# State-space layer, softmax attention and mixture-of-experts feed-forward, all semaphore-ordered

A Trainium2 kernel in raw Bass, and a series of changes to it. Each change is traced through the code, then its result is given.

The printed functions hold a state-space and QKV phase, an attention phase and an expert phase, each a block whose engines run their own instruction streams and are ordered by semaphores. Attention treats 16 groups of four heads, with a software pipeline whose steps 1 to 12 sit in a loop that is unrolled by two. In step c PE computes the 32 score tiles of group c into banks 0 to 3, ACT exponentiates them into the three-deep `probs` ring, and PE accumulates `probs` times `v_pad` in banks 6 and 7, five tiles behind. Between these PE fills "strips" in banks 4 and 5, in the order given by `plan`: "a" strips whose row maxima DVE takes for later groups, an "m" transpose of the negated maxima, and "o" transposes of the previous group's output, which ACT has copied to `o_sb`. `strip_filled`, `strip_read`, `scores_ready`, `probs_ready`, `pv_done`, `o_copied` and the load semaphores carry the order by running counts.

## The inputs

The reference program's inputs, by name, type and shape:

~~~text
L0_attn_u: float32 [4, 1024, 128]
L0_attn_in_proj_w: float32 [800, 128]
L0_attn_conv_w: float32 [512, 4]
L0_attn_conv_b: float32 [512]
L0_attn_dt_bias: float32 [32]
L0_attn_A_log: float32 [32]
L0_attn_ln_w: float32 [256]
L0_attn_out_proj_w: float32 [128, 256]
L0_ffn_ln1_w: float32 [128]
L0_ffn_ln2_w: float32 [128]
L0_ffn_wq: float32 [128, 128]
L0_ffn_wk: float32 [128, 128]
L0_ffn_wv: float32 [128, 128]
L0_ffn_wo: float32 [128, 128]
L0_ffn_gate_w: float32 [8, 128]
L0_ffn_w1: float32 [8, 256, 128]
L0_ffn_w2: float32 [8, 128, 256]
L0_ffn_w3: float32 [8, 256, 128]
L0_c: float32 [4, 128]
L0_wmod: float32 [128, 768]
~~~

## The kernel

This version passes the check below. Parts that the changes do not touch are left out, as marked.

~~~python
from contextlib import ExitStack
import concourse.bass as bass
from concourse import mybir
F32 = mybir.dt.float32
BF16 = mybir.dt.bfloat16
U32 = mybir.dt.uint32
ALU = mybir.AluOpType
ACT = mybir.ActivationFunctionType
AXX = mybir.AxisListType.X
P = 128
B, L, D = 4, 1024, 128
NT = L // P
TILES = B * NT
NH, HP, DI, DS = 32, 8, 256, 128
PROJ = 2 * DI + 2 * DS + NH
TAPS = 4
AH, AD = 16, 8
HG = AH // 4
NE, FF = 8, 256
LN_EPS, RMS_EPS = 1e-5, 1e-5
GATE_MIN = 0.25
SCALE = float(AD) ** -0.5
LN_EXP_SET = "natural_log_exp_and_others"
Z0, XBC0, DT0 = 0, DI, 2 * DI + 2 * DS
BLOCKS = (2, 3, 0, 1)
Q_PART = (0, 1, 0, 2, 0, 1)
K_PART = (0, 0, 1, 0, 2, 1)
STACK = 8
MAX_ROW = 6
class Steps:
    def __init__(self, engine, order, base):
        self.engine, self.order, self.base, self.n = engine, order, base, 0
    def add(self, instruction):
        self.n += 1
        instruction.then_inc(self.order, 1)
    def settle(self):
        self.engine.wait_ge(self.order, self.base + self.n)
def spread(ap, n):
    return ap.unsqueeze(2).to_broadcast([ap.shape[0], ap.shape[1], n])
def repeat(ap, n):
    return ap.unsqueeze(1).to_broadcast([ap.shape[0], n, ap.shape[1]])
def state_space_and_qkv(nc, w, keep, scratch):
    ctx = ExitStack()
    with ctx:
        def sb(name, shape, dt=F32):
            return ctx.enter_context(nc.sbuf_tensor(name, shape, dt))
        def sem(name):
            return ctx.enter_context(nc.semaphore(name))
        NQ = B * NH // 4
        PER_B = NH // 4
        RING = 4
        TURN_AT, ROWS_AT, INPUTS_AT = 4, 5, 6
        STATE_AT, SCALE_AT, YOFF_AT, ADD_AT = 4, 5, 6, 7
        COPY_AT, BACK_AT, Y_AT, STATS_AT = 1, 2, 3, 4
# ... lines 55 to 76 left out
        bank = ctx.enter_context(nc.psum_tensor("bank_a", [P, 8, 512], F32))
# ... lines 78 to 264 left out
        MOD_LOADED, LOADED, SEG_LOADED = 16 * len(mod_loads), 16 * len(loads), 16 * len(seg_loads)
        block = ctx.enter_context(nc.Block())
        @block.sync
        def _(sp):
            for dst, src in mod_loads:
                sp.dma_start(dst, src).then_inc(mod_loaded, 16)
            for b in range(B):
                sp.dma_start(x_all[:, b * NT:(b + 1) * NT, :], xd[:, b * NT:(b + 1) * NT, :]).then_inc(x_loaded, 16)
            for dst, src in loads:
                sp.dma_start(dst, src).then_inc(loaded, 16)
            for dst, src in seg_loads:
                sp.dma_start(dst, src).then_inc(seg_loaded, 16)
            for b in range(B):
                sp.dma_start(q_stack[:, b, MAX_ROW:, :], w["q_pad"]).then_inc(pads_stored, 16)
                sp.dma_start(k_stack[:, b, MAX_ROW:, :], w["k_pad"]).then_inc(pads_stored, 16)
            def build_segments(u, b):
                wait(sp, diff_ready, NQ * u - NQ + PER_B * (b + 1))
                sp.sem_inc(sp_turn, 1)
                sp.wait_ge(parts_ready, u + 1)
                sp.sem_inc(sp_turn, 1)
                for k in range(3):
                    heads = cs_part[NH * b:NH * (b + 1), k, :]
                    sp.dma_start(seg_rhs[3 * NH + k:3 * NH + k + 1, b, :], heads).then_inc(seg_built[b], 16)
                    sp.dma_start(seg_lhs[NH * k:NH * (k + 1), b, :], heads).then_inc(seg_built[b], 16)
            def store_qkv(v):
                sp.wait_ge(split_ready, v + 1)
                sp.sem_inc(sp_turn, 1)
                tokens = bass.ds(v * P, P)
                for c in range(MAX_ROW):
                    sp.dma_start(q_stack[:, :, c, tokens],
                                 qk_part[:, Q_PART[c], 0, :].rearrange("p (b s) -> p b s", b=B)).then_inc(qk_stored, 16)
                    sp.dma_start(k_stack[:, :, c, tokens],
                                 qk_part[:, K_PART[c], 1, :].rearrange("p (b s) -> p b s", b=B)).then_inc(qk_stored, 16)
                sp.wait_ge(v_copied, v + 1)
                sp.sem_inc(sp_turn, 1)
                sp.dma_start(v_scr[:, :, :, v, :],
                             v_rows[:].rearrange("p b (g c) -> p b g c", g=HG)).then_inc(v_stored, 16)
            run(sp, None,
                [(31, store_qkv)],
                [(13, lambda u: build_segments(u, 0)), (15, lambda u: build_segments(u, 1)),
                 (22, lambda u: build_segments(u, 2)), (30, lambda u: build_segments(u, 3))])
            sp.wait_ge(qk_stored, 16 * 2 * MAX_ROW * NT)
            sp.wait_ge(v_stored, 16 * NT)
            sp.wait_ge(pads_stored, 16 * 2 * B)
        @block.scalar
        def _(act):
            A = nc.scalar.activation
# ... lines 312 to 335 left out
            def copy_yT(t, b):
                act.wait_ge(ydiag_ready, NQ * t + PER_B * (b + 1))
                wait(act, yback_ready, B * t + b)
                nc.scalar.copy(y_rowsT[:], bank[:, 3, 0:DI]).then_inc(yT_copied, 1)
            def core(t, k):
                if k == 30 or (k == 0 and isinstance(t, int) and t == 0):
                    nc.scalar.preload_act_table_set(LN_EXP_SET)
                exponential(t, k)
                if k % PER_B == ROWS_AT and k // PER_B + 1 < B:
                    copy_rows(t, k // PER_B + 1)
                if k % PER_B == COPY_AT and k > PER_B:
                    copy_yT(t, k // PER_B - 1)
            def modulate(u):
# ... lines 349 to 363 left out
            def channels(j):
                def copy(u):
                    wait(act, halo_ready, u)
                    act.wait_ge(xbc_ready, 4 * u + j + 1)
                    nc.scalar.copy(pre[:, BLOCKS[j], :, TAPS - 1:],
                                   bank[:, j % 2, :].rearrange("p (b s) -> p b s", b=B)).then_inc(pre_ready, 1)
                return copy
            def keep_z(k):
                def copy(u):
                    wait(act, z_copied, u)
                    act.wait_ge(z_ready, 2 * u + k + 1)
                    nc.scalar.copy(z_new[:, 2 * k:2 * k + 2, :], bank[:, 1 - k, :]).then_inc(z_kept, 1)
                return copy
            def silus(u):
                act.wait_ge(z_kept, 2 * u + 2)
# ... lines 379 to 388 left out
            def copy_gT(k):
                def copy(v):
                    act.wait_ge(gT_ready, 2 * v + k + 1)
                    nc.scalar.copy(yT[:, 2 * k:2 * k + 2, :, :].rearrange("p b k s -> p (b k s)"),
                                   bank[:, k, :]).then_inc(yT_ready, 1)
                return copy
            def rstd_of_h2(v):
                act.wait_ge(stat2_ready, v + 1)
# ... lines 397 to 417 left out
            def copy_k(v):
                act.wait_ge(qk_ready, 2 * v + 2)
                nc.scalar.copy(qk[:, 1, :], bank[:, 1, :]).then_inc(qk_copied, 1)
                act.wait_ge(qk_copied, 2 * v + 2)
                nc.scalar.copy(qk_part[:, 0, :, :], qk[:]).then_inc(part0_ready, 1)
            def second_part(v):
                act.wait_ge(rest_ready, v + 1)
                nc.scalar.copy(qk_part[:, 1, :, :], qk_rest[:]).then_inc(part1_ready, 1)
            def copy_v(v):
                wait(act, v_stored, 16 * v)
                act.wait_ge(vrow_ready, v + 1)
                nc.scalar.copy(v_rows[:].rearrange("p b c -> p (b c)"), bank[:, 0, :]).then_inc(v_copied, 1)
            run(act, core,
                [(1, lambda v: copy_yT(v, B - 1)), (5, rstd_of_y), (10, copy_gT(0)), (12, copy_gT(1)), (17, rstd_of_h2),
# ... lines 432 to 436 left out
        def _(pool):
            G = nc.gpsimd
# ... lines 439 to 456 left out
            def core(t, k):
                b = k // PER_B
                if k % PER_B == INPUTS_AT and b + 1 < B:
                    inputs_by_dt(t, b + 1)
                if k % PER_B == SCALE_AT:
# ... lines 462 to 501 left out
        def _(dve):
            V = nc.vector
# ... lines 504 to 526 left out
            def as_heads(ap):
                return ap.rearrange("p (h c) -> p h c", h=NH)
# ... lines 529 to 553 left out
            def core(t, k):
# ... lines 555 to 558 left out
                if k % PER_B == ADD_AT:
                    add_state(t, b)
                if k % PER_B == Y_AT and b:
                    add_y(t, b - 1)
                if k % PER_B == STATS_AT and b:
                    y_stats(t, b - 1)
            def normalise_x(u):
# ... lines 566 to 570 left out
            LEAD_STEPS = 9
# ... lines 572 to 613 left out
            def tap(j, k):
                def one(u):
                    for jj in (j, j + 1):
                        n = BLOCKS[jj]
                        taps = pre[:, n, :, k:k + P]
                        if k == 0:
                            dve.wait_ge(pre_ready, 4 * u + jj + 1)
                            wait(dve, xc_ready, 4 * u)
                            V.tensor_scalar(conv[:, n, :, :], taps, conv_w[:, n, 0:1], conv_b[:, n:n + 1],
                                            ALU.mult, ALU.add).then_inc(tap_done, 1)
                        else:
                            dve.wait_ge(tap_done, 12 * u + 6 * (j // 2) + 2 * (k - 1) + (jj - j) + 1)
                            V.scalar_tensor_tensor(out=conv[:, n, :, :], in0=taps, scalar=conv_w[:, n, k:k + 1],
                                                   in1=conv[:, n, :, :], op0=ALU.mult, op1=ALU.add
                                                   ).then_inc(tap_done if k < TAPS - 1 else conv_ready, 1)
                return one
            def make_gates(u):
                if not (isinstance(u, int) and u == 0):
                    return
                dve.wait_ge(mod_read, 1)
# ... lines 634 to 658 left out
            def keep_halo(u):
                V.tensor_copy(pre[:, :, :, 0:TAPS - 1], pre[:, :, :, P:P + TAPS - 1]).then_inc(halo_ready, 1)
            def end_y(v):
                add_y(v, B - 1)
# ... lines 663 to 714 left out
        def _(pe):
            MM, TR = nc.tensor.matmul, nc.tensor.transpose
# ... lines 717 to 725 left out
            def difference(t, k):
                b, q = k // PER_B, k % PER_B
                wait(pe, seg_ready, NQ * t + k - 1)
                if q == 0 and isinstance(t, int) and t == 0:
                    pe.wait_ge(seg_loaded, SEG_LOADED)
                if q == 0:
# ... lines 732 to 737 left out
            def diagonal(t, k):
# ... lines 739 to 742 left out
                pe.wait_ge(mix_ready, NQ * t + k + 1)
                half, r = q // 4, q % 4
                for j in range(4):
                    last = MM(bank[32 * j:32 * j + 32, 3, half * P:(half + 1) * P],
                              x_pad[:, b % 2, 4 * half + j, 32 * r:32 * r + 32], mix[:, k % RING, j, :],
                              start=(r == 0), stop=(r == 3))
                last.then_inc(ydiag_ready, 1)
# ... lines 750 to 769 left out
            def core(t, k):
# ... lines 771 to 774 left out
                b = k // PER_B
                if k % PER_B == TURN_AT and b + 1 < B:
                    turn(t, b + 1)
                if k % PER_B == STATE_AT:
                    use_state(t, b)
                if k % PER_B == BACK_AT and b:
                    turn_back(t, b - 1)
            def turn_xn(u):
# ... lines 783 to 815 left out
            def project_z(k):
                def project(u):
                    if k == 0:
                        pe.wait_ge(decays_ready, u + 1)
                    else:
                        pe.wait_ge(parts_ready, u + 1)
                        wait(pe, x1_ready, u - 1)
# ... lines 823 to 827 left out
            def turn_g(k):
                def turn_half(v):
                    if isinstance(v, int) and v + 2 >= NT:
                        pe.wait_ge(v_copied, v)
                        pe.wait_ge(qk_copied, 2 * v)
                    else:
                        pe.wait_ge(pre_ready, 4 * v + 11 + k)
                    for b in (2 * k, 2 * k + 1):
# ... lines 836 to 841 left out
            def project_out(v):
                pe.wait_ge(gates_ready, 1)
                if not isinstance(v, int) or v + 2 < NT:
                    pe.wait_ge(parts_ready, v + 3)
                for b in range(B):
# ... lines 847 to 852 left out
            def turn_n2(v):
                pe.wait_ge(z_kept, 2 * NT if isinstance(v, int) and v + 2 >= NT else 2 * v + 6)
                pe.wait_ge(n2_ready, v + 1)
                for b in range(B):
# ... lines 857 to 868 left out
            def end_diagonal(v):
                diagonal(v, NQ - 1)
            run(pe, core,
                [(0, end_diagonal), (2, lambda v: turn_back(v, B - 1)), (9, turn_g(0)), (10, turn_g(1)),
                 (13, project_out), (23, turn_n2), (25, project_qk), (27, project_v)],
                [(2, turn_xn), (4, project_dt), (5, project_channels(0)), (6, project_channels(1)),
                 (7, project_channels(2)), (8, project_channels(3)), (11, sum_to), (13, sum_all), (14, project_z(0)), (15, project_z(1)),
                 (30, lambda u: turn(u, 0)), (30, lambda u: difference(u, 0)), (31, lambda u: difference(u, 1))])
def attention(nc, w, keep, scratch):
    ctx = ExitStack()
    with ctx:
        def sb(name, shape, dt=F32):
            return ctx.enter_context(nc.sbuf_tensor(name, shape, dt))
        def sem(name):
            return ctx.enter_context(nc.semaphore(name))
        GROUPS = B * HG
        KT = NT
        PER = 4 * KT
        TILES_A = 2 * PER
        AHEAD = 16
        O_AT = 10
        STRIPS = TILES_A + 3
        RING = 3
        QUARTER = L // 4
        bank = ctx.enter_context(nc.psum_tensor("bank_c", [P, 8, 512], F32))
        attn, ident = keep["attn_all"], keep["ident"]
        ka = sb("ka", [P, 2, 2, L], BF16)
        qa = sb("qa", [P, 2, 4, L], BF16)
        qb = sb("qb", [P, 2, 2, L], BF16)
        kb = sb("kb", [P, 2, 4, L], BF16)
        v_in = sb("v_in", [P, 2, KT, 4, AD])
        v_pad = sb("v_pad", [P, 2, KT, 4, 32])
        probs = sb("probs", [P, RING, 4, L])
        row_max = sb("row_max", [P, 2, 2, PER])
        neg_max = sb("neg_max", [P, 2, PER])
        max_part = sb("max_part", [PER, 3, P], BF16)
        max_rest = sb("max_rest", [PER, P])
        o_sb = sb("o_sb", [P, L])
        inv = sb("inv", [P, 2, 16])
        a_loaded = [sem(f"a_loaded{i}") for i in range(2)]
        b_loaded = [sem(f"b_loaded{i}") for i in range(2)]
        v_loaded = [sem(f"v_loaded{i}") for i in range(2)]
        qa_zeroed = sem("qa_zeroed")
        kb_zeroed = sem("kb_zeroed")
        max_placed = sem("max_placed")
        ones_ready = sem("ones_ready")
        v_ready = sem("v_padded")
        experts_loaded = sem("experts_loaded")
        strip_filled = sem("strip_filled")
        strip_read = sem("strip_read")
        maxT_wanted = sem("maxT_wanted")
        max_split = sem("max_split")
        scores_ready = sem("scores_ready")
        probs_ready = sem("probs_ready")
        pv_done = sem("pv_done")
        o_copied = sem("o_copied")
        inv_ready = sem("inv_ready")
        dve_order = sem("dve_order_c")
        sp_turn = sem("sp_turn_c")
        pool_turn = sem("pool_turn_c")
        q_d = scratch["q"].rearrange("b (g j i) d c s -> (b g) (i d c) j s", g=HG, j=2)
        k_d = scratch["k"].rearrange("b (g j i) d c s -> (b g) (i d c) j s", g=HG, j=2)
        q_one = scratch["q"].rearrange("b (g j i) d c s -> (b g) i (d c) j s", g=HG, j=2)
        k_one = scratch["k"].rearrange("b (g j i) d c s -> (b g) i (d c) j s", g=HG, j=2)
        v_d = scratch["v"].rearrange("b g p t (h d) -> (b g) p t h d", h=4)
        def plan(i, c):
            g = c if i is None else None
            if g == -1:
                strips = [("a", 0, j) for j in range(TILES_A)] + [("m", 0, 0)]
            else:
                strips = [("a", c + 1, j) for j in range(AHEAD, TILES_A)] + [("m", c + 1, 0)]
                if g == GROUPS - 1:
                    strips = []
                if g != 0:
                    strips[O_AT if strips else 0:O_AT if strips else 0] = [("o", c - 1, 0), ("o", c - 1, 1)]
            if g is None or g < GROUPS - 2:
                strips += [("a", c + 2, j) for j in range(AHEAD)]
            return strips
        LOOPS = (GROUPS - 4) // 2
        counts = {-1: 0, 0: TILES_A + 1 + AHEAD}
        counts[1] = counts[0] + STRIPS - 2
        for g in range(2, GROUPS + 1):
            counts[g] = counts[g - 1] + len(plan(None, g - 1))
        assert counts[3] - counts[1] == 2 * STRIPS
        def before(i, c):
            if i is None:
                return counts[c]
            return counts[1] + (2 * i + c - 1) * STRIPS
        def group(i, c):
            return c if i is None else 2 * i + c
        def slot_round(i, c):
            return c // 2 if i is None else i + c // 2
        def steps(engine, step):
            step(None, 0)
            with engine.Fori(0, LOOPS) as i:
                step(i, 1)
                step(i, 2)
            for g in range(GROUPS - 3, GROUPS):
                step(None, g)
        def strip_bank(i, c, n):
            return 5 - n % 6 if i is None and c == -1 else 4 + n % 2
        block = ctx.enter_context(nc.Block())
        @block.sync
        def _(sp):
            def load_a(i, c):
                sp.dma_start(ka[:, c % 2, :, :], k_d[group(i, c)]).then_inc(a_loaded[c % 2], 16)
                for odd in range(2):
                    sp.dma_start(qa[64 * odd:64 * odd + 64, c % 2, odd::2, :],
                                 q_one[group(i, c), odd]).then_inc(a_loaded[c % 2], 16)
            def load_b(i, c):
                sp.dma_start(qb[:, c % 2, :, :], q_d[group(i, c)]).then_inc(b_loaded[c % 2], 16)
                for odd in range(2):
                    sp.dma_start(kb[64 * odd:64 * odd + 64, c % 2, odd::2, :],
                                 k_one[group(i, c), odd]).then_inc(b_loaded[c % 2], 16)
                sp.dma_start(v_in[:, c % 2, :, :, :], v_d[group(i, c)]).then_inc(v_loaded[c % 2], 16)
            def place_max(i, c):
                sp.wait_ge(max_split, group(i, c) + 1)
                sp.wait_ge(b_loaded[c % 2], 48 * (slot_round(i, c) + 1))
                sp.sem_inc(sp_turn, 1)
                for h in range(4):
                    for k in range(3):
                        row = 64 * (h % 2) + STACK * k + MAX_ROW
                        sp.dma_start(qb[row:row + 1, c % 2, h // 2, :],
                                     max_part[KT * h:KT * (h + 1), k, :]).then_inc(max_placed, 16)
            sp.wait_ge(qa_zeroed, 2)
            load_a(None, 0)
            load_a(None, 1)
            sp.wait_ge(kb_zeroed, 2)
            load_b(None, 0)
            place_max(None, 0)
            def step(i, c):
                g = c if i is None else None
                if g is None or g + 2 < GROUPS:
                    sp.wait_ge(strip_read, before(i, c))
                    sp.sem_inc(sp_turn, 1)
                    load_a(i, c + 2)
                if g is None or g + 1 < GROUPS:
                    if g != 0:
                        sp.wait_ge(pv_done, KT * group(i, c))
                        sp.sem_inc(sp_turn, 1)
                    load_b(i, c + 1)
                    place_max(i, c + 1)
            expert_loads = [(keep["wo"][:], w["wo_T"]), (keep["rms2_col"][:], w["ln2_col"]),
                            (keep["router"][:], w["gate_w_T"]),
                            (keep["expert_no"][:], w["expert_no"].partition_broadcast(P)),
                            (keep["w1"][:], w["w1_T"]), (keep["w3"][:], w["w3_T"]), (keep["w2"][:], w["w2_T"])]
            for dst, src in expert_loads:
                sp.dma_start(dst, src).then_inc(experts_loaded, 16)
            steps(sp, step)
            sp.wait_ge(experts_loaded, 16 * len(expert_loads))
            sp.wait_ge(max_placed, 16 * 12 * GROUPS)
        @block.gpsimd
        def _(pool):
            for slot in range(2):
                nc.gpsimd.memset(kb[:, slot, :, :], 0.0).then_inc(kb_zeroed, 1)
            nc.gpsimd.memset(v_pad[:], 1.0).then_inc(ones_ready, 1)
            pool.wait_ge(ones_ready, 1)
            def pad(i, c):
                pool.wait_ge(v_loaded[c % 2], 16 * (slot_round(i, c) + 1))
                pool.sem_inc(pool_turn, 1)
                nc.gpsimd.tensor_copy(v_pad[:, c % 2, :, :, 0:AD], v_in[:, c % 2, :, :, :]).then_inc(v_ready, 1)
            def step(i, c):
                if i is None and c == GROUPS - 1:
                    return
                if i is not None or c > 0:
                    pool.wait_ge(pv_done, KT * group(i, c))
                    pool.sem_inc(pool_turn, 1)
                pad(i, c + 1)
            pad(None, 0)
            steps(pool, step)
        @block.scalar
        def _(act):
            def step(i, c):
                for n in range(PER):
                    kt, h = n // 4, n % 4
                    act.wait_ge(scores_ready, group(i, c) * PER + n + 1)
                    used = kt - (1 if kt < KT % RING else RING - 1)
                    if i is not None or group(i, c) * KT + used > 0:
                        act.wait_ge(pv_done, group(i, c) * KT + used)
                    nc.scalar.activation(probs[:, kt % RING, h, :],
                                         bank[:, 2 * (n % 2):2 * (n % 2) + 2, :].rearrange("p a s -> p (a s)"),
                                         ACT.Exp).then_inc(probs_ready, 1)
                    if n == 4 and (i is not None or c > 0):
                        copy_o(i, c - 1)
            def copy_o(i, c):
                act.wait_ge(pv_done, KT * (group(i, c) + 1))
                nc.scalar.copy(o_sb[:], bank[:, 6:8, :].rearrange("p a s -> p (a s)")).then_inc(o_copied, 1)
            steps(act, step)
            copy_o(None, GROUPS - 1)
        @block.tensor
        def _(pe):
            MM, TR = nc.tensor.matmul, nc.tensor.transpose
            def fill(i, c, n, strip, wait):
                kind, of, j = strip
                if wait is not None:
                    pe.wait_ge(strip_read, wait)
                to = bank[:, strip_bank(i, c, n), :]
                if kind == "a":
                    if j in (0, AHEAD):
                        pe.wait_ge(a_loaded[of % 2], 48 * (slot_round(i, of) + 1))
                    h, qt, half = j // (2 * KT), j // 2 % KT, j % 2
                    last = MM(to, qa[:, of % 2, h, qt * P:(qt + 1) * P],
                              ka[:, of % 2, h // 2, half * 512:(half + 1) * 512], start=True, stop=True)
                elif kind == "m":
                    pe.wait_ge(maxT_wanted, group(i, of) + 1)
                    last = TR(to[0:PER, 0:P], neg_max[:, of % 2, :], ident[:])
                else:
                    pe.wait_ge(o_copied, group(i, of) + 1)
                    for k in range(4):
                        last = TR(to[:, k * P:(k + 1) * P], o_sb[:, (4 * j + k) * P:(4 * j + k + 1) * P], ident[:])
                last.then_inc(strip_filled, 1)
            def fills(i, c):
                base, out = before(i, c), []
                for n, strip in enumerate(plan(i, c)):
                    if i is None and c == -1:
                        need = n - 5 if n > 5 else None
                    else:
                        need = base + n - (1 if n else 0)
                    out.append((i, c, n, strip, need))
                return out
            def scores(i, c, n):
                kt, h = n // 4, n % 4
                if n == 0 and i is None and c == 0:
                    pe.wait_ge(strip_read, counts[0])
                if n == 0:
                    pe.wait_ge(b_loaded[c % 2], 48 * (slot_round(i, c) + 1))
                    pe.wait_ge(max_placed, 16 * 12 * (group(i, c) + 1))
                if i is not None or c > 0 or n >= 2:
                    pe.wait_ge(probs_ready, group(i, c) * PER + n - 1)
                for half in range(2):
                    last = MM(bank[:, 2 * (n % 2) + half, :], kb[:, c % 2, h, kt * P:(kt + 1) * P],
                              qb[:, c % 2, h // 2, half * 512:(half + 1) * 512], start=True, stop=True)
                last.then_inc(scores_ready, 1)
            def with_v(i, c, kt, quarter):
                if quarter == 0:
                    pe.wait_ge(probs_ready, group(i, c) * PER + 4 * kt + 4)
                if kt == 0 and quarter == 0:
                    pe.wait_ge(v_ready, group(i, c) + 1)
                    if i is not None or c > 0:
                        pe.wait_ge(o_copied, group(i, c))
                for h in range(4):
                    at = quarter % 2 * QUARTER
                    last = MM(bank[32 * h:32 * h + 32, 6 + quarter // 2, at:at + QUARTER], v_pad[:, c % 2, kt, h, :],
                              probs[:, kt % RING, h, quarter * QUARTER:(quarter + 1) * QUARTER],
                              start=(kt == 0 and quarter % 2 == 0), stop=(kt == KT - 1 and quarter % 2 == 1))
                if quarter == 3:
                    last.then_inc(pv_done, 1)
            for f in fills(None, -1):
                fill(*f)
            def step(i, c):
                todo = fills(i, c)
                g = c if i is None else None
                def fill_to(end, n):
                    while todo and todo[0][2] < end and not (todo[0][3][0] == "o" and n < 5):
                        fill(*todo.pop(0))
                for n in range(PER):
                    scores(i, c, n)
                    fill_to((2 * n + 1) * STRIPS // (2 * PER), n)
                    if n >= 5:
                        with_v(i, c, (n - 5) // 4, (n - 5) % 4)
                    elif g != 0:
                        with_v(i, c - 1, (n - 5) // 4 + KT, (n - 5) % 4)
                    fill_to((n + 1) * STRIPS // PER, n)
                assert not todo
            steps(pe, step)
            for n in range(5):
                with_v(None, GROUPS - 1, (n - 5) // 4 + KT, (n - 5) % 4)
            n = len(plan(None, GROUPS - 1))
            for half in range(2):
                fill(None, GROUPS - 1, half, ("o", GROUPS - 1, half), counts[GROUPS])
        @block.vector
        def _(dve):
            V = nc.vector
            def read(i, c, n, strip, at):
                kind, of, j = strip
                slot = of % 2
                dve.wait_ge(strip_filled, at + n + 1)
                frm = bank[:, strip_bank(i, c, n), :]
                if kind == "a":
                    V.tensor_reduce(row_max[:, slot, j % 2, j // 2:j // 2 + 1], frm, AXX, ALU.max).then_inc(strip_read, 1)
                elif kind == "m":
                    parts, rest = max_part, max_rest
                    order = 3 * group(i, of)
                    if i is not None or of > 0:
                        dve.wait_ge(max_placed, 16 * 12 * group(i, of))
                    V.tensor_copy(parts[:, 0, :], frm[0:PER, 0:P]).then_inc(dve_order, 1)
                    dve.wait_ge(dve_order, order + 2)
                    V.tensor_tensor(rest[:], frm[0:PER, 0:P], parts[:, 0, :], ALU.subtract).then_inc(strip_read, 1)
                    dve.wait_ge(strip_read, at + n + 1)
                    V.tensor_copy(parts[:, 1, :], rest[:]).then_inc(dve_order, 1)
                    dve.wait_ge(dve_order, order + 3)
                    V.tensor_tensor(parts[:, 2, :], rest[:], parts[:, 1, :], ALU.subtract).then_inc(max_split, 1)
                else:
                    outs = frm.rearrange("p (t h e) -> p t h e", t=4, h=4)
                    V.reciprocal(inv[:, j, :].rearrange("p (t h) -> p t h", t=4), outs[:, :, :, AD]).then_inc(inv_ready, 1)
                    dve.wait_ge(inv_ready, 2 * group(i, of) + j + 1)
                    g = group(i, of)
                    V.tensor_tensor(attn_g[:, bass.ds(g * KT * 4 * AD + j * 4 * 4 * AD, 4 * 4 * AD)]
                                    .rearrange("p (t h d) -> p t h d", t=4, h=4),
                                    outs[:, :, :, 0:AD],
                                    inv[:, j, :].rearrange("p (t h) -> p t h", t=4).unsqueeze(3)
                                    .to_broadcast([P, 4, 4, AD]), ALU.mult).then_inc(strip_read, 1)
            def combine(i, of, at, n):
                dve.wait_ge(strip_read, at + n)
                V.tensor_tensor(neg_max[:, of % 2, :], row_max[:, of % 2, 0, :], row_max[:, of % 2, 1, :],
                                ALU.max).then_inc(dve_order, 1)
                dve.wait_ge(dve_order, 3 * group(i, of) + 1)
                V.tensor_scalar(neg_max[:, of % 2, :], neg_max[:, of % 2, :], -1.0, None, ALU.mult).then_inc(maxT_wanted, 1)
            def step(i, c):
                at = before(i, c)
                strips = plan(i, c)
                for n, strip in enumerate(strips):
                    if strip[0] == "m":
                        combine(i, strip[1], at, n)
                    read(i, c, n, strip, at)
            attn_g = attn[:].rearrange("p n d -> p (n d)")
            for slot in range(2):
                V.memset(qa[:, slot, :, :], 0.0).then_inc(qa_zeroed, 1)
            step(None, -1)
            steps(dve, step)
            for half in range(2):
                read(None, GROUPS - 1, half, ("o", GROUPS - 1, half), counts[GROUPS])
def experts_and_out(nc, keep, out):
    ctx = ExitStack()
    with ctx:
        def sb(name, shape, dt=F32):
            return ctx.enter_context(nc.sbuf_tensor(name, shape, dt))
        def sem(name):
            return ctx.enter_context(nc.semaphore(name))
        bank = ctx.enter_context(nc.psum_tensor("bank_d", [P, 8, 512], F32))
        x1_all = keep["x_all"][:].rearrange("p (b t) d -> p b t d", b=B)
        h2_all = keep["h2_all"][:].rearrange("p (b t) d -> p b t d", b=B)
        attn = keep["attn_all"][:].rearrange("p n d -> p (n d)").rearrange("p (b g t c) -> p b g t c", b=B, g=HG, t=NT)
        gate_rows, ident = keep["gate_rows"], keep["ident"]
        KB = FF // P
        AT = (0, 1, 3, 4)
# ... lines 1205 to 1260 left out
        def steps(engine, lead_up, main):
            for part in lead_up(0):
                part()
            with engine.Fori(0, NT - 1) as t:
                main(t, lead_up(t + 1))
            main(NT - 1, None)
        block = ctx.enter_context(nc.Block())
        @block.sync
        def _(sp):
            with sp.Fori(0, NT) as t:
                sp.wait_ge(result_ready, t + 1)
                sp.sem_inc(sp_turn, 1)
                sp.dma_start(out_rows[t], result[:]).then_inc(stored, 16)
            sp.wait_ge(stored, 16 * (NT + 1))
        @block.tensor
        def _(pe):
            MM, TR = nc.tensor.matmul, nc.tensor.transpose
            def lead_up(t):
                def turn_attention():
                    pe.wait_ge(attn_taken, t + 1)
                    for b in range(B):
                        last = TR(bank[:, 0, b * P:(b + 1) * P], a_rows[:, b, :], ident[:])
                    last.then_inc(aT_ready, 1)
                def project():
                    pe.wait_ge(aT_copied, t + 1)
                    for b in range(B):
                        last = MM(bank[:, 1, b * D:(b + 1) * D], aT[:, b, :], wo[:], start=True, stop=True)
                    last.then_inc(o_ready, 1)
                def turn_norm():
                    pe.wait_ge(n3_ready, t + 1)
                    for b in range(B):
                        last = TR(bank[:, 0, b * P:(b + 1) * P], n3[:, b, :], ident[:])
                    last.then_inc(n3T_ready, 1)
                def route():
                    pe.wait_ge(next_ready, t + 1)
                    for b in range(B):
                        last = MM(bank[:, 1, b * NE:(b + 1) * NE], n3T_next[:, b, :], router[:], start=True, stop=True)
                    last.then_inc(logits_ready, 1)
                return [turn_attention, project, turn_norm, route]
            def main(t, parts):
                def up(e):
                    for k in range(KB):
                        n = e * KB + k
                        pe.wait_ge(hidden_ready, t * NE * KB + n - 1 + 2)
                        for m, ws in enumerate((w1, w3)):
                            last = MM(bank[:, 2 + 2 * m + n % 2, :], ws[:, e, k * P:(k + 1) * P],
                                      n3T[:].rearrange("p b s -> p (b s)"), start=True, stop=True)
                            last.then_inc(up_ready, 1)
                def down(e):
                    pe.wait_ge(hidden_ready, t * NE * KB + (e + 1) * KB + 2)
                    pe.wait_ge(added, t * NE + e - 1 + 2)
                    for b in range(B):
                        for k in range(KB):
                            last = MM(bank[:, 6 + e % 2, b * D:(b + 1) * D], hidden[:, e % 2, k, b * P:(b + 1) * P],
                                      w2[:, e, k, :], start=(k == 0), stop=(k == KB - 1))
                    last.then_inc(down_ready, 1)
                pe.wait_ge(n3T_set, t + 1)
                for e in range(NE):
                    up(e)
                    if e:
                        down(e - 1)
                    if parts and e in AT:
                        parts[AT.index(e)]()
                down(NE - 1)
            steps(pe, lead_up, main)
        @block.scalar
        def _(act):
            A = nc.scalar.activation
            def lead_up(t):
                def take_attention():
                    for b in range(B):
                        last = nc.scalar.copy(a_rows[:, b, :].rearrange("p (g c) -> p g c", g=HG), attn[:, b, :, t, :])
                    last.then_inc(attn_taken, 1)
                def copy_turned():
                    act.wait_ge(aT_ready, t + 1)
                    nc.scalar.copy(aT[:].rearrange("p b s -> p (b s)"), bank[:, 0, :]).then_inc(aT_copied, 1)
                def root():
                    act.wait_ge(h3_ready, t + 1)
                    for b in range(B):
                        last = A(squares[:, b, :], h3_next[:, b, :], ACT.Square, accum_out=sumsq[:, b:b + 1])
                    last.then_inc(act_order, 1)
                    act.wait_ge(act_order, t * 2 + 1)
                    A(rms[:], sumsq[:], ACT.Ln, scale=1.0 / D, bias=eps[:]).then_inc(act_order, 1)
                    act.wait_ge(act_order, t * 2 + 2)
                    A(rms[:], rms[:], ACT.Exp, scale=-0.5).then_inc(rms_ready, 1)
                def scale_turned():
                    act.wait_ge(n3T_ready, t + 1)
                    A(n3T_next[:].rearrange("p b s -> p (b s)"), bank[:, 0, :], ACT.Copy,
                      scale=rms2_col[:, 0:1]).then_inc(next_ready, 1)
                def exp_gap():
                    act.wait_ge(gap_ready, t + 1)
                    A(second[:], gap[:], ACT.Exp).then_inc(second_ready, 1)
                return [take_attention, copy_turned, root, scale_turned, exp_gap]
            def main(t, parts):
                act.wait_ge(next_ready, t + 1)
                act.wait_ge(silu_ready, t * NE * KB + 1)
                nc.scalar.copy(n3T[:], n3T_next[:]).then_inc(n3T_set, 1)
                if parts:
                    parts[0]()
                for e in range(NE):
                    for k in range(KB):
                        n = e * KB + k
                        act.wait_ge(up_ready, 2 * (t * NE * KB + n + 1))
                        act.wait_ge(hidden_ready, t * NE * KB + n - 1 + 2)
                        A(silu[:, n % 2, :], bank[:, 2 + n % 2, :], ACT.Silu).then_inc(silu_ready, 1)
                    if parts and e in (0, 2, 3, 5):
                        parts[{0: 1, 2: 2, 3: 3, 5: 4}[e]]()
            act.sem_inc(silu_ready, 1)
            act.wait_ge(eps_ready, 1)
            steps(act, lead_up, main)
        @block.vector
        def _(dve):
            V = nc.vector
# ... lines 1374 to 1376 left out
            LEAD_STEPS = 8
# ... lines 1378 to 1418 left out
            def main(t, parts):
# ... lines 1420 to 1433 left out
                for e in range(NE):
# ... lines 1435 to 1439 left out
                    if e:
                        add(e - 1)
                    if parts and e in (1, 2, 5, 6):
                        parts[{1: 0, 2: 1, 5: 2, 6: 3}[e]]()
                add(NE - 1)
# ... lines 1445 to 1451 left out
def program(nc, w, out):
    with ExitStack() as ctx:
        def sb(name, shape, dt=F32):
            return ctx.enter_context(nc.sbuf_tensor(name, shape, dt))
# ... lines 1456 to 1461 left out
        scratch = {
            "q": nc.dram_tensor("q_stack", (B, AH, AD, STACK, L), BF16, kind="Internal").ap(),
            "k": nc.dram_tensor("k_stack", (B, AH, AD, STACK, L), BF16, kind="Internal").ap(),
            "v": nc.dram_tensor("v_groups", (B, HG, P, NT, 4 * AD), F32, kind="Internal").ap(),
# ... lines 1466 to 1473 left out
def kernel(**inputs):
# ... lines 1475 to 1481 left out
    def put(name, a):
        laid[name] = _np.ascontiguousarray(a)
# ... lines 1484 to 1498 left out
    put("w2_T", _np.asarray(inputs["L0_ffn_w2"]).reshape(NE, D, FF // P, P).transpose(3, 0, 2, 1))
    at = _np.arange(P)
    put("ident", _np.eye(P, dtype=_np.float32))
    put("ident_h", _np.eye(P, dtype=bf16))
    put("tri", _np.stack([at[:, None] <= at[None], at[:, None] > at[None],
                          _np.ones((P, P), bool)]).astype(_np.float32))
    put("neg_mask", _np.where(at[None] < at[:, None], -3e38, 0.0).astype(bf16))
    put("ones_h", _np.ones((3, B * P), bf16))
    put("expert_no", _np.arange(NE, dtype=_np.float32))
    put("neg_delta", _np.tile(_np.repeat(-_np.eye(NH), P, axis=1), (3, 1)).astype(bf16))
    pad = _np.zeros((AH, AD, STACK - MAX_ROW, L), bf16)
    put("q_pad", pad.reshape(P, STACK - MAX_ROW, L))
    pad = pad.copy()
    pad[:, 0:3, 0] = 1
    put("k_pad", pad.reshape(P, STACK - MAX_ROW, L))
    nc = _bacc.Bacc("TRN2", target_bir_lowering=False, num_devices=1)
    w = {k: nc.dram_tensor(f"in_{k}", a.shape, _mybir.dt.from_np(a.dtype), kind="ExternalInput").ap()
         for k, a in laid.items()}
    out = nc.dram_tensor("out_x", (B, L, D), F32, kind="ExternalOutput").ap()
# ... lines 1518 to 1521 left out
~~~

## The check

Each version is built for the chip and then run in the instruction-level simulator with its race detector on. The run must end, and the outputs must be finite and agree with the reference within bounds. A version can fail by a data race (a PSUM bank conflict among them), a semaphore race, a deadlock, NaN or inf, wrong values, a read of memory that it has not written, or a refusal by the build. The simulator fills memory that was never written with NaN and refuses most reads of bytes that still belong to an earlier tile.

## Change 1, to the kernel above

~~~diff
--- before.py
+++ after.py
@@ -885,8 +885,8 @@
         KT = NT
         PER = 4 * KT
         TILES_A = 2 * PER
-        AHEAD = 16
-        O_AT = 10
+        AHEAD = 20
+        O_AT = 12
         STRIPS = TILES_A + 3
         RING = 3
         QUARTER = L // 4
@@ -1073,7 +1073,7 @@
                     pe.wait_ge(maxT_wanted, group(i, of) + 1)
                     last = TR(to[0:PER, 0:P], neg_max[:, of % 2, :], ident[:])
                 else:
-                    pe.wait_ge(o_copied, group(i, of) + 1)
+                    pe.wait_ge(o_copied, 2 * group(i, of) + j + 1)
                     for k in range(4):
                         last = TR(to[:, k * P:(k + 1) * P], o_sb[:, (4 * j + k) * P:(4 * j + k + 1) * P], ident[:])
                 last.then_inc(strip_filled, 1)
~~~

The change raises AHEAD from 16 to 20 and O_AT from 10 to 12, and makes the "o" branch of fill wait for o_copied to reach 2 * group(i, of) + j + 1. Two things are to be checked: whether the plan, counts and a_loaded waits stay consistent with the new AHEAD and O_AT, and whether copy_o's increments of o_copied can reach each awaited value before PE must proceed.

`STRIPS = TILES_A + 3` is 67 whatever `AHEAD` is. A middle step's `plan` lists 44 "a" strips of group c + 1 (j = 20 to 63), one "m", two "o" at indices 12 and 13, and 20 "a" strips of group c + 2, again 67. `counts` is built from `AHEAD` and `plan`, and `if j in (0, AHEAD):` puts the `a_loaded` wait on the first strip of each part. This place holds.

`copy_o` is one copy per group with `.then_inc(o_copied, 1)`, reached once per step from step 1 on, after `n == 4`. In step 1 the "o" strips belong to group 0 and wait for 1 and 2. Group 0's copy gives 1, so PE passes index 12 at n = 6. Then `fill_to` with end 7 * 67 // 32 = 14 takes index 13, which waits for 2.

The second increment is group 1's copy, in step 2. Before it ACT needs n = 7 of step 1, that is `scores_ready` at 32 + 8 = 40. PE has issued n = 0 to 6, giving 39, and the next `scores` stands behind its own wait. PE and ACT wait for each other.

Verdict: it deadlocks.

Result: the version deadlocked.

~~~text
DeadlockException: Deadlock detected!
simulate(): machine quiescent with 14 timeline(s) still parked — deadlock:
  Core 0: PE waits for ACT, ACT waits for PE.
  The program has branches, so an instruction said to be still to come may never run.
  Core 0: PE is stuck at I-5495 (Matmult, kernel.py:1078): o_copied (Sem215) is 1 and must be >= 2. ACT I-4194 (TensorCopy, kernel.py:1055) adds 1 on each pass of its loop, and ACT is stuck in that loop at I-4208; 5 more instructions would add to it.
  Core 0: ACT is stuck at I-4208 (EventSemaphore, just before kernel.py:1048): scores_ready (Sem212) is 39 and must be >= 40. PE I-5359 (Matmult, kernel.py:1099) adds 1 on each pass of its loop, and PE is stuck in that loop at I-5495; 159 more instructions would add to it.
[cut]
~~~

## Change 2, to the kernel above

~~~diff
--- before.py
+++ after.py
@@ -1073,7 +1073,7 @@
                     pe.wait_ge(maxT_wanted, group(i, of) + 1)
                     last = TR(to[0:PER, 0:P], neg_max[:, of % 2, :], ident[:])
                 else:
-                    pe.wait_ge(o_copied, group(i, of) + 1)
+                    pe.wait_ge(o_copied, 2 * group(i, of) + j + 1)
                     for k in range(4):
                         last = TR(to[:, k * P:(k + 1) * P], o_sb[:, (4 * j + k) * P:(4 * j + k + 1) * P], ident[:])
                 last.then_inc(strip_filled, 1)
~~~

The change makes the "o" branch of fill wait for o_copied to reach 2 * group(i, of) + j + 1 instead of group(i, of) + 1. Two things are to be checked: whether copy_o raises o_copied to each awaited value without needing work that PE issues after that wait, and whether with_v's own wait on o_copied uses the same count per group.

From step 1 on ACT calls `copy_o(i, c - 1)` once per step, after `n == 4`, and the call ends in a single `.then_inc(o_copied, 1)` for all 1024 columns of `o_sb`. In step 1 the "o" strips are of group 0, so the new wait asks for 1 at j = 0 and 2 at j = 1. Their indices are 10 and 11. At n = 5 the first `fill_to` ends at 11 * 67 // 64 = 11 and takes index 10; group 0's copy supplies the 1, because PE issued quarter 3 of kt 7 at n = 4. The second `fill_to` ends at 6 * 67 // 32 = 12 and takes index 11, which waits for 2.

Only group 1's copy adds the second 1, in step 2. ACT must first pass n = 6 of step 1, which needs `scores_ready` at 32 + 7 = 39. PE has issued n = 0 to 5, so it stands at 38, and `scores` for n = 6 is behind the blocked transpose.

`with_v` still waits for `group(i, c)`, one count per group, which is 1 in step 1 and was met. The two lines count differently, and PE and ACT deadlock at the second "o" strip.

Verdict: it deadlocks.

Result: the version deadlocked.

~~~text
DeadlockException: Deadlock detected!
simulate(): machine quiescent with 14 timeline(s) still parked — deadlock:
  Core 0: PE waits for ACT, ACT waits for PE.
  The program has branches, so an instruction said to be still to come may never run.
  Core 0: PE is stuck at I-5470 (Matmult, kernel.py:1078): o_copied (Sem215) is 1 and must be >= 2. ACT I-4194 (TensorCopy, kernel.py:1055) adds 1 on each pass of its loop, and ACT is stuck in that loop at I-4203; 5 more instructions would add to it.
  Core 0: ACT is stuck at I-4203 (EventSemaphore, just before kernel.py:1048): scores_ready (Sem212) is 38 and must be >= 39. PE I-5351 (Matmult, kernel.py:1099) adds 1 on each pass of its loop, and PE is stuck in that loop at I-5470; 159 more instructions would add to it.
[cut]
~~~

## Change 3, to the kernel above

~~~diff
--- before.py
+++ after.py
@@ -885,8 +885,8 @@
         KT = NT
         PER = 4 * KT
         TILES_A = 2 * PER
-        AHEAD = 16
-        O_AT = 10
+        AHEAD = 20
+        O_AT = 12
         STRIPS = TILES_A + 3
         RING = 3
         QUARTER = L // 4
@@ -921,6 +921,7 @@
         scores_ready = sem("scores_ready")
         probs_ready = sem("probs_ready")
         pv_done = sem("pv_done")
+        first_half_done = sem("first_half_done")
         o_copied = sem("o_copied")
         inv_ready = sem("inv_ready")
         dve_order = sem("dve_order_c")
@@ -942,7 +943,8 @@
                 if g != 0:
                     strips[O_AT if strips else 0:O_AT if strips else 0] = [("o", c - 1, 0), ("o", c - 1, 1)]
             if g is None or g < GROUPS - 2:
-                strips += [("a", c + 2, j) for j in range(AHEAD)]
+                ahead = [("a", c + 2, j) for j in range(AHEAD)]
+                strips = strips[:-1] + ahead[:2] + strips[-1:] + ahead[2:]
             return strips
         LOOPS = (GROUPS - 4) // 2
         counts = {-1: 0, 0: TILES_A + 1 + AHEAD}
@@ -1048,13 +1050,17 @@
                     nc.scalar.activation(probs[:, kt % RING, h, :],
                                          bank[:, 2 * (n % 2):2 * (n % 2) + 2, :].rearrange("p a s -> p (a s)"),
                                          ACT.Exp).then_inc(probs_ready, 1)
-                    if n == 4 and (i is not None or c > 0):
-                        copy_o(i, c - 1)
-            def copy_o(i, c):
-                act.wait_ge(pv_done, KT * (group(i, c) + 1))
-                nc.scalar.copy(o_sb[:], bank[:, 6:8, :].rearrange("p a s -> p (a s)")).then_inc(o_copied, 1)
+                    if n in (3, 4) and (i is not None or c > 0):
+                        copy_o(i, c - 1, n - 3)
+            def copy_o(i, c, half):
+                if half == 0:
+                    act.wait_ge(first_half_done, group(i, c) + 1)
+                else:
+                    act.wait_ge(pv_done, KT * (group(i, c) + 1))
+                nc.scalar.copy(o_sb[:, half * 512:(half + 1) * 512], bank[:, 6 + half, :]).then_inc(o_copied, 1)
             steps(act, step)
-            copy_o(None, GROUPS - 1)
+            copy_o(None, GROUPS - 1, 0)
+            copy_o(None, GROUPS - 1, 1)
         @block.tensor
         def _(pe):
             MM, TR = nc.tensor.matmul, nc.tensor.transpose
@@ -1073,7 +1079,7 @@
                     pe.wait_ge(maxT_wanted, group(i, of) + 1)
                     last = TR(to[0:PER, 0:P], neg_max[:, of % 2, :], ident[:])
                 else:
-                    pe.wait_ge(o_copied, group(i, of) + 1)
+                    pe.wait_ge(o_copied, 2 * group(i, of) + j + 1)
                     for k in range(4):
                         last = TR(to[:, k * P:(k + 1) * P], o_sb[:, (4 * j + k) * P:(4 * j + k + 1) * P], ident[:])
                 last.then_inc(strip_filled, 1)
@@ -1104,13 +1110,15 @@
                     pe.wait_ge(probs_ready, group(i, c) * PER + 4 * kt + 4)
                 if kt == 0 and quarter == 0:
                     pe.wait_ge(v_ready, group(i, c) + 1)
-                    if i is not None or c > 0:
-                        pe.wait_ge(o_copied, group(i, c))
+                if kt == 0 and quarter % 2 == 0 and (i is not None or c > 0):
+                    pe.wait_ge(o_copied, 2 * group(i, c) - 1 + quarter // 2)
                 for h in range(4):
                     at = quarter % 2 * QUARTER
                     last = MM(bank[32 * h:32 * h + 32, 6 + quarter // 2, at:at + QUARTER], v_pad[:, c % 2, kt, h, :],
                               probs[:, kt % RING, h, quarter * QUARTER:(quarter + 1) * QUARTER],
                               start=(kt == 0 and quarter % 2 == 0), stop=(kt == KT - 1 and quarter % 2 == 1))
+                if quarter == 1 and kt == KT - 1:
+                    last.then_inc(first_half_done, 1)
                 if quarter == 3:
                     last.then_inc(pv_done, 1)
             for f in fills(None, -1):
@@ -1178,9 +1186,9 @@
                 at = before(i, c)
                 strips = plan(i, c)
                 for n, strip in enumerate(strips):
-                    if strip[0] == "m":
-                        combine(i, strip[1], at, n)
                     read(i, c, n, strip, at)
+                    if strip[0] == "a" and strip[2] == TILES_A - 1:
+                        combine(i, strip[1], at, n + 1)
             attn_g = attn[:].rearrange("p n d -> p (n d)")
             for slot in range(2):
                 V.memset(qa[:, slot, :, :], 0.0).then_inc(qa_zeroed, 1)
~~~

The change raises AHEAD and O_AT, splits copy_o into two halves signalled by first_half_done and pv_done, runs combine earlier, and places the "m" strip after two strips of the following group. Two things are to be checked: whether every wait on o_copied protects the matching half of o_sb and banks 6 and 7, and whether combine reads a complete row_max and sets neg_max before the "m" transpose.

In step c `copy_o` copies bank 6 to `o_sb[:, 0:512]` after n = 3 and bank 7 to the other half after n = 4, so `o_copied` reaches 2c - 1, then 2c. "o" strip j waits for 2(c - 1) + j + 1, its own half. `with_v` at kt 0 waits for 2c - 1 before quarter 0 restarts bank 6 and for 2c before quarter 2 restarts bank 7. `first_half_done` sits on quarter 1 of kt 7, issued at n = 2, and `pv_done` reaches 8c at n = 4; matmuls complete in program order (the Trainium skill, "TensorE: Matmul & The Clock Gate"), so each bank is final when copied. "o" strips come at n = 5 or 6, after both signals, and the closing pair waits for 31 and 32, the full total.

In a middle step strip j = 63 has index 45 and "m" index 48. `combine(i, strip[1], at, n + 1)` waits until index 45 is read, so all 64 columns of its `row_max` slot are written; the two strips between use the other slot. `maxT_wanted` follows the negation and reaches c + 2, the value "m" awaits. ACT's two copies follow the exponentials of n = 3 and n = 4, whose scores PE issues ahead of the "o" strips, and SP issues `load_a` for the two strips between before it waits for `max_split`.

Verdict: it passes the check.

Result: the version passed the check.

## Change 4, to the kernel above

~~~diff
--- before.py
+++ after.py
@@ -942,7 +942,8 @@
                 if g != 0:
                     strips[O_AT if strips else 0:O_AT if strips else 0] = [("o", c - 1, 0), ("o", c - 1, 1)]
             if g is None or g < GROUPS - 2:
-                strips += [("a", c + 2, j) for j in range(AHEAD)]
+                ahead = [("a", c + 2, j) for j in range(AHEAD)]
+                strips = strips[:-1] + ahead[:2] + strips[-1:] + ahead[2:]
             return strips
         LOOPS = (GROUPS - 4) // 2
         counts = {-1: 0, 0: TILES_A + 1 + AHEAD}
@@ -1178,9 +1179,9 @@
                 at = before(i, c)
                 strips = plan(i, c)
                 for n, strip in enumerate(strips):
-                    if strip[0] == "m":
-                        combine(i, strip[1], at, n)
                     read(i, c, n, strip, at)
+                    if strip[0] == "a" and strip[2] == TILES_A - 1:
+                        combine(i, strip[1], at, n + 1)
             attn_g = attn[:].rearrange("p n d -> p (n d)")
             for slot in range(2):
                 V.memset(qa[:, slot, :, :], 0.0).then_inc(qa_zeroed, 1)
~~~

The change places the "m" strip after the first two "a" strips of the following group and runs combine right after the last "a" strip of its own group is read. Two things are to be checked: whether fill and read keep the same strip order, banks and strip_read counts in every step, and whether combine sees all of its row_max slot and raises maxT_wanted without a circular wait.

`fills` and DVE's `step` both enumerate `plan(i, c)`, and both take the bank from `strip_bank(i, c, n)`. The new list is a permutation of the old one, so lengths stay 81, 65, 67, 51 and 2, and `counts` is unchanged. In a middle step strip j = 63 has index 49, the two strips of group c + 2 have 50 and 51, and "m" has 52. Each fill still waits for `strip_read` at base + n - 1 (base for n = 0, and n - 5 over the prologue's six banks), so the earlier strip of its bank has been read. Strip 50 needs `load_a(i, c + 2)`, which SP issues on `before(i, c)`, ahead of its wait for this step's `max_split`.

`combine(i, strip[1], at, n + 1)` waits for `strip_read` at `at` + 50, hence for all 64 entries of slot (c + 1) % 2. Strips 50 and 51 write slot c % 2. `combine` makes `dve_order` 3 * (c + 1) + 1, and the "m" read takes it to + 2 and + 3, as its waits ask; "a" reads do not touch it.

`maxT_wanted` reaches c + 2 after index 49 alone, while PE asks for it at index 52. DVE therefore never needs "m" before it releases "m".

Verdict: it passes the check.

Result: the version passed the check.

## Change 5, on top of change 3

~~~diff
--- before.py
+++ after.py
@@ -943,8 +943,7 @@
                 if g != 0:
                     strips[O_AT if strips else 0:O_AT if strips else 0] = [("o", c - 1, 0), ("o", c - 1, 1)]
             if g is None or g < GROUPS - 2:
-                ahead = [("a", c + 2, j) for j in range(AHEAD)]
-                strips = strips[:-1] + ahead[:2] + strips[-1:] + ahead[2:]
+                strips += [("a", c + 2, j) for j in range(AHEAD)]
             return strips
         LOOPS = (GROUPS - 4) // 2
         counts = {-1: 0, 0: TILES_A + 1 + AHEAD}
~~~

The change puts the "m" strip back directly after its group's last "a" strip, ahead of all strips of the following group, while combine still runs after that last strip is read. Two things are to be checked: whether combine finishes neg_max and raises maxT_wanted before PE's "m" transpose needs it, and whether strip_read, strip_filled and dve_order counts still match the order of strips.

In DVE's `step`, `combine` runs in the iteration of the strip with `strip[2] == TILES_A - 1`, directly after its `read`. With `AHEAD` at 20 a middle step has that strip at index 45 and "m" at 46; in the prologue they are 63 and 64. PE fills 45 first, and DVE's read of it waits for no later strip. `combine` then waits for `strip_read` at `at` + 46, takes the maximum of the full slot, and the negation raises `maxT_wanted` to c + 2. PE's "m" fill asks for exactly c + 2 and for `strip_read` at base + 45. Neither needs "m" itself, so the transpose reads a finished `neg_max`.

PE and DVE walk the same `plan`, whose length stays 85, 65, 67, 47 or 2, and each strip adds one to `strip_filled` and one to `strip_read`. In a middle step "m" lies in bank 4, last used by index 44, which base + 45 covers. `dve_order` gets one increment from `combine` and two from the "m" read: 3 * of + 1, + 2, + 3, matching `order + 2` and `order + 3`. The following "a" strips write the other `row_max` slot.

Verdict: it passes the check.

Result: the version passed the check.

## Change 6, on top of change 3

~~~diff
--- before.py
+++ after.py
@@ -1079,7 +1079,7 @@
                     pe.wait_ge(maxT_wanted, group(i, of) + 1)
                     last = TR(to[0:PER, 0:P], neg_max[:, of % 2, :], ident[:])
                 else:
-                    pe.wait_ge(o_copied, 2 * group(i, of) + j + 1)
+                    pe.wait_ge(o_copied, group(i, of) + 1)
                     for k in range(4):
                         last = TR(to[:, k * P:(k + 1) * P], o_sb[:, (4 * j + k) * P:(4 * j + k + 1) * P], ident[:])
                 last.then_inc(strip_filled, 1)
~~~

The change makes the "o" branch of fill wait for o_copied to reach group(i, of) + 1, while copy_o still increments o_copied once per half. Two things are to be checked: whether each "o" transpose is ordered after copy_o writes the half of o_sb it reads, through this wait or with_v's earlier ones, and whether the closing fills for GROUPS - 1 are ordered likewise.

`copy_o` adds one to `o_copied` per half, so in step c half 0 of group c - 1 brings it to 2c - 1 and half 1 to 2c. The "o" wait is now for c, the same for j = 0 and j = 1. In step 1 both ask for 1, which half 0 alone supplies. The strips have indices 12 and 13, both filled at n = 6. For j = 0 that count, and `with_v` at n = 5, cover columns 0 to 511.

For j = 1 the transposes read `o_sb` columns 512 to 1023, written by half 1. `with_v` waits for 2c only at quarter 2, issued at n = 7. The `scores` call at n = 6 waits for `probs_ready` at 32 + 5, the exponential of n = 4; ACT copies half 1 after that exponential. No wait PE has passed covers the copy, so this read races with ACT's write to `o_sb`.

The closing fills ask for 16 although their halves raise 31 and 32; the last five `with_v` calls have kt 6 or 7 and wait for no `o_copied`. They are unordered too, but step 1 comes first.

Verdict: it fails with a data race.

Result: the version failed with a data race.

~~~text
RaceCondition: Single-core race (core 0)
READ(o_sb) without proper synchronization with prior op WRITE(o_sb) which is Activation instruction #652, but this READ is only synchronized with Activation instructions through #651.
Prior Instruction I-4196 : ACT TensorCopy wait:S[pv_done]>=R[Activation_tmp_4167] out=[dt.float32@o_sb_set+512:[[1024, 128], [1, 512]]] in=[dt.float32@bank_c_set+3584:[[4096, 128], [1, 512]]]  update:S[o_copied]++1
Current Instruction I-5505 :  PE Matmult wait:S[o_copied]>=R[PE_tmp_5363] out=[dt.float32@bank_c_set+2560:[[4096, 128], [1, 128]]] in=[dt.float32@ident_set:[[128, 128], [1, 128]], dt.float32@o_sb_set+512:[[1024, 128], [1, 128]]] start_tensor_calc=True stop_tensor_calc=True is_transpose=True tile_size=(128, 128) tile_position=(0, 0) 
~~~
